# A change to a kernel

A Trainium2 kernel in raw Bass. Each change is traced through the code before it is run; then its result is given, and at the end why.

## The inputs

From the reference program:

~~~python
kernel_name = 'mk_seq_preln_d1_jaxref_r8_5cc6df'
_drawn_inputs = setup_inputs
def setup_inputs(seed: int=0):
    np.random.seed(seed)
    _w = jnp.asarray
    def _L0_attn_setup():
        import jax, jax.numpy as jnp
        import numpy as np
        HEADS = 16
        DIM_HEAD = 64
        ROT_DIM = 32
        SCALE = DIM_HEAD ** (-0.5)
        def _rope(x):
            n = x.shape[2]
            inv_freq = 1.0 / 10000.0 ** (jnp.arange(0, ROT_DIM, 2, dtype=jnp.float32) / ROT_DIM)
            ang = jnp.arange(n, dtype=jnp.float32)[:, None] * inv_freq[None, :]
            cos, sin = (jnp.cos(ang), jnp.sin(ang))
            x_rot, x_pass = (x[..., :ROT_DIM], x[..., ROT_DIM:])
            x1 = x_rot[..., 0::2]
            x2 = x_rot[..., 1::2]
            y1 = x1 * cos - x2 * sin
            y2 = x2 * cos + x1 * sin
            y = jnp.stack([y1, y2], axis=-1).reshape(x_rot.shape)
            return jnp.concatenate([y, x_pass], axis=-1)
        key = jax.random.key(seed)
        ks = jax.random.split(key, 5)
        b, n, d = (4, 256, 128)
        inner = HEADS * DIM_HEAD
        return {'queries': jax.random.normal(ks[0], (b, n, d), jnp.float32), 'Wq': jax.random.normal(ks[1], (d, inner), jnp.float32) * d ** (-0.5), 'Wkv': jax.random.normal(ks[2], (d, 2 * inner), jnp.float32) * d ** (-0.5), 'Wout': jax.random.normal(ks[3], (inner, d), jnp.float32) * inner ** (-0.5), 'bout': jnp.zeros((d,), jnp.float32)}
    _L0_attn_in = _L0_attn_setup()
    def _L0_ffn_setup():
        import jax, jax.numpy as jnp
        import numpy as np
        D_MODEL, D_FF, RANK = (128, 512, 32)
        B, S = (4, 512)
        key = jax.random.key(seed)
        ks = jax.random.split(key, 7)
        return {'x': jax.random.normal(ks[0], (B, S, D_MODEL), dtype=jnp.float32), 'U1': jax.random.normal(ks[1], (D_MODEL, RANK), dtype=jnp.float32) * 0.02, 'V1': jax.random.normal(ks[2], (RANK, D_FF), dtype=jnp.float32) * 0.02, 'b1': jnp.zeros((D_FF,), dtype=jnp.float32), 'U2': jax.random.normal(ks[3], (D_FF, RANK), dtype=jnp.float32) * 0.02, 'V2': jax.random.normal(ks[4], (RANK, D_MODEL), dtype=jnp.float32) * 0.02, 'b2': jnp.zeros((D_MODEL,), dtype=jnp.float32)}
    _L0_ffn_in = _L0_ffn_setup()
    _d = {'L0_attn_queries': _L0_attn_in['queries'], 'L0_attn_Wq': _L0_attn_in['Wq'], 'L0_attn_Wkv': _L0_attn_in['Wkv'], 'L0_attn_Wout': _L0_attn_in['Wout'], 'L0_attn_bout': _L0_attn_in['bout'], 'L0_ffn_U1': _L0_ffn_in['U1'], 'L0_ffn_V1': _L0_ffn_in['V1'], 'L0_ffn_b1': _L0_ffn_in['b1'], 'L0_ffn_U2': _L0_ffn_in['U2'], 'L0_ffn_V2': _L0_ffn_in['V2'], 'L0_ffn_b2': _L0_ffn_in['b2']}
    _x0 = _d['L0_attn_queries']
    _d['L0_attn_queries'] = jax.random.normal(jax.random.fold_in(jax.random.key(seed), 1), (4, 1024, 128), dtype=_x0.dtype)
    del _x0
    return _d
def setup_inputs(seed=0):
    import zlib
    import numpy as np
    out = dict(_drawn_inputs(seed))
    spreads = {'L0_attn_bout': (0.0, 0.1), 'L0_ffn_b1': (0.0, 0.8), 'L0_ffn_b2': (0.0, 0.336)}
    factors = {'L0_ffn_U1': 8.0, 'L0_ffn_V1': 8.0, 'L0_ffn_U2': 8.0, 'L0_ffn_V2': 8.0}
    for name, (base, spread) in spreads.items():
        noise = np.random.default_rng([zlib.crc32(name.encode()), seed]).standard_normal(out[name].shape)
        drawn = base * np.exp(spread * noise) if base else spread * noise
        out[name] = jnp.asarray(drawn.astype(out[name].dtype))
    for name, factor in factors.items():
        out[name] = (out[name] * factor).astype(out[name].dtype)
    return out
~~~

## The kernel

This version passes the check below. Parts that the changes do not touch are left out, as marked.

~~~python
from contextlib import ExitStack
import numpy as np
import concourse.bass as bass
from concourse import mybir
from concourse.alu_op_type import AluOpType as ALU
ACT = mybir.ActivationFunctionType
AX = mybir.AxisListType.X
F32, F16 = mybir.dt.float32, mybir.dt.float16
B, N, D = 4, 1024, 128
HEADS, DH, ROT = 16, 64, 32
FF, RANK = 512, 32
P = 128
TILES = B * N // P
KT = N // P
GH = 4
GROUPS = B * HEADS // GH
GPB = HEADS // GH
STEPS = GH * KT
HALF = N // 2
WSCALE = 16.0
MSCALE = 4096.0
EXP_SCALE = DH ** -0.5 / (WSCALE * WSCALE)
EPS = 1e-5
HAND = 4 * 16
ROWS = 2 * 16
PV_LAG = 4
LEAD = 12
SLOTS = 8
SPREAD = 4 * 16
CHUNK = 4
FC = TILES // CHUNK
EARLY = (B - 1) * KT // CHUNK
PRE_CHUNKS = KT // CHUNK
QK_TILES = [(w, c, t) for w in "qk" for c in range(2) for t in ("rot", "pass")]
PROJ = QK_TILES + [("v", 0, c) for c in range(2)]
QK_AT = (0, 2, 4, 7, 8, 10, 12, 14)
V_AT = {16: (1, 0), 17: (1, 1), 24: (0, 0), 26: (0, 1)}
DEN_AT = {6: 1, 20: 0}
INVERT_AT = {9: 1, 23: 0}
NORM_AT = {15: 1, 25: 0}
OUT_AT = {18: (1, 0), 22: (1, 1), 28: (0, 0), 30: (0, 1)}
SUM_AT = {7: 0, 1: 1, 3: 2}
STATS_AT = {2: 2, 4: 3}
APPLY_AT = (1, 3, 5, 7, 9, 11)
BIAS_AT = (13, 15, 17, 19, 21, 23)
TURN_X0_AT = (6, 18, 21, 22, 25, 27)
TURN_X_AT = (4, 7, 8, 10, 12, 14)
DOWN_AT = (19, 21, 23, 24, 26, 29)
LATE_BIAS_AT = (14, 16, 18, 20, 22, 24)
HAND_ORDER = [("qk", 3), ("max", 1), ("sums", 1), ("inverse", 1), ("spread", 1), ("max", 2), ("qk", 0),
              ("qk", 1), ("sums", 0), ("max", 3), ("inverse", 0), ("spread", 0), ("qk", 2), ("max", 4)]
def tiles_of(first, last):
    out = []
    for t in range(STEPS):
        if t in QK_AT and not last:
            out.append((t, "proj", QK_TILES[QK_AT.index(t)]))
        if t in V_AT and not (last and V_AT[t][0] == 0):
            out.append((t, "proj", ("v",) + V_AT[t]))
        if first and t in TURN_X0_AT:
            out.append((t, "turn_x", (0, PRE_CHUNKS + TURN_X0_AT.index(t))))
        if last and t in TURN_X_AT:
            out.append((t, "turn_x", (1, TURN_X_AT.index(t))))
        if last and t in DOWN_AT:
            out.append((t, "down", DOWN_AT.index(t)))
        if t in DEN_AT and not (first and DEN_AT[t]):
            out.append((t, "den", DEN_AT[t]))
        if t in OUT_AT and not (first and OUT_AT[t][0]):
            out.append((t, "out", OUT_AT[t]))
    return out
PRE_TILES = len(PROJ)
FIRST_TILES = len(tiles_of(True, False))
MID_TILES = len(tiles_of(False, False))
class Iteration:
    def __init__(self, i, first=False, last=False):
        self.i, self.first, self.last = i, first, last
        self.tiles = tiles_of(first, last)
        self.tile0 = PRE_TILES if first else PRE_TILES + FIRST_TILES + (i - 1) * MID_TILES
    def step(self, t):
        return self.i * STEPS + t
    def pair(self, back):
        return self.i * 2 - back
    def at(self, t):
        return [(n, tile[1], tile[2]) for n, tile in enumerate(self.tiles) if tile[0] == t]
def build(nc, x_d, wq_d, wkv_d, wout_d, bout_d, u1_d, v1_d, b1_d, u2_d, v2_d, b2_d, rope_d, ident_d, out_d):
    with ExitStack() as ctx:
        def sb(name, shape, dt):
            return ctx.enter_context(nc.sbuf_tensor(name, shape, dt))
        def pb(name, shape, dt):
            return ctx.enter_context(nc.psum_tensor(name, shape, dt))
        def sem(name):
            return ctx.enter_context(nc.semaphore(name))
        den_d = nc.dram_tensor("den", (4, HALF), F32, kind="Internal").ap()
        X = sb("X", [P, TILES, D], F32)
        XT = sb("XT", [P, 2, B * N], F16)
        WQK = sb("WQK", [P, 2, 2, 2, HEADS * ROT], F16)
        WV = sb("WV", [P, 2, HEADS * DH], F16)
        WO = sb("WO", [P, HEADS // 2, D], F32)
        ROPE = sb("ROPE", [P, 2, N], F32)
        IDENT = sb("IDENT", [P, P], F32)
        BO = sb("BO", [P, D], F32)
        B2 = sb("B2", [P, D], F32)
        B1 = sb("B1", [P, FF // P], F32)
        B1R = sb("B1R", [FF // P, P], F32)
        U1 = sb("U1", [P, RANK], F32)
        V1 = sb("V1", [3 * RANK, FF], F32)
        U2 = sb("U2", [P, FF // P, RANK], F32)
        V2 = sb("V2", [4 * RANK, D], F32)
        U1P = sb("U1P", [P, 2, 3, RANK], F16)
        V1P = sb("V1P", [3 * RANK, FF], F16)
        WRAW = sb("WRAW", [P, 3, HEADS * DH], F32)
        QK = sb("QK", [P, GH, 4, N], F16)
        KHL = QK[:, :, 0, :]
        KMH = QK[:, :, 1, :]
        QHH = QK[:, :, 2, :]
        QML = QK[:, :, 3, :]
        V = sb("V", [P, GH, KT * DH], F32)
        STAGE = sb("STAGE", [P, 4, 2, N], F16)
        HIGH, LOW = {"k": STAGE[:, 1], "q": STAGE[:, 2]}, {"k": STAGE[:, 0], "q": STAGE[:, 3]}
        T1 = sb("T1", [P, 512], F32)
        T2 = sb("T2", [P, 512], F32)
        YR = sb("YR", [P, 512], F32)
        PF = sb("PF", [P, SLOTS, N], F32)
        SA = sb("SA", [P, 2, N], F32)
        SUM = sb("SUM", [P, 2, N], F32)
        ONES = sb("ONES", [P, 32], F32)
        DS = sb("DS", [P, HALF], F32)
        RT = sb("RT", [P, 16], F32)
        RI = sb("RI", [P, 16], F32)
        RB = sb("RB", [P, 2, HALF], F32)
        OS = sb("OS", [P, 2, 2, HALF], F32)
        MX = sb("MX", [P, 2, KT], F32)
        MN = sb("MN", [P, 2, KT], F16)
        ST = sb("ST", [P, TILES, 6], F32)
        MV = sb("MV", [P, TILES, 2], F32)
        VE = sb("VE", [P, TILES], F32)
        MINUS_HALF = sb("MINUS_HALF", [P, TILES], F32)
        RSTD = sb("RSTD", [P, TILES], F32)
        XN = PF[:, :, :].rearrange("p a (t d) -> p (a t) d", d=D)
        XN2 = WRAW[:, :, :].rearrange("p a (t d) -> p (a t) d", d=D)
        DOWN = STAGE[:, 0:2, :, :].rearrange("p a b c -> p (a b c)")
        H = [QK[:, h, :, :].rearrange("p a b -> p (a b)").bitcast(F32) for h in range(2)]
        QT = QK[:, 3, :, :].rearrange("p a b -> p (a b)").bitcast(F32)
        S = pb("S", [P, N], F32)
        M = pb("M", [P, 2, N], F32)
        O = pb("O", [P, HALF], F32)
        T = pb("TILE", [P, 512], F32)
        HB = [M[:, side, z * 512:(z + 1) * 512] for side in range(2) for z in range(2)]
        OB = [O[:, :], S[:, 0:512]]
        TB = [T[:, :], S[:, 512:1024]]
        FIRST_UNITS = [M[:, 0, :], M[:, 1, :], S[:, :]]
# ... lines 151 to 173 left out
        SMALL = 12 * 16
        def wait(e, s, value):
            if not (isinstance(value, int) and value <= 0):
                e.wait_ge(s, value)
        def freed(kind, args, it):
            if kind == "proj":
                w, c, t = args
                g = it.i + 1
                if t == "rot":
                    return rot_read, g * 4 + "qk".index(w) * 2 + c + 1
                if t == "pass":
# ... lines 185 to 193 left out
        def before(it, n):
            if n >= 1:
                return it.tiles[n - 1][1:], it
            if it.first:
                return ("proj", PROJ[-1]), Iteration(-1)
            prev = Iteration(it.i - 1) if not (isinstance(it.i, int) and it.i == 1) else Iteration(0, first=True)
            return prev.tiles[-1][1:], prev
        def rows_of(nth):
            return (nth * KT, (nth + 1) * KT) if nth < B else ((nth - B) * CHUNK, (nth - B + 1) * CHUNK)
        def normalised(phase, t):
            if phase == 0:
                return XN[:, t, :] if t < KT else XN2[:, t - KT, :]
            return XN2[:, t, :] if t < EARLY * CHUNK else XN[:, t - EARLY * CHUNK, :]
        def ln_stats(e, nth):
            if nth < B:
                e.wait_ge(x_in[nth], 16)
            for t in range(*rows_of(nth)):
                bs = e.bn_stats(ST[:, t, :], X[:, t, :])
            bs.then_inc(stats, 1)
        def ln_aggr(e, nth):
            t0, t1 = rows_of(nth)
            e.wait_ge(stats, nth + 1)
            for t in range(t0, t1):
                ba = e.bn_aggr(MV[:, t, :], ST[:, t, :])
            ba.then_inc(aggr, 1)
            e.wait_ge(aggr, nth + 1)
            e.tensor_scalar(VE[:, t0:t1], MV[:, t0:t1, 1], EPS, None, ALU.add).then_inc(var_eps, 1)
        def ln_rstd(e, nth):
            t0, t1 = rows_of(nth)
            e.wait_ge(var_eps, nth + 1)
            e.tensor_tensor(RSTD[:, t0:t1], VE[:, t0:t1], MINUS_HALF[:, t0:t1], ALU.pow).then_inc(rstd, 1)
        def ln_apply(e, phase, c):
            e.wait_ge(rstd, (B + c if phase else c * CHUNK // KT) + 1)
            for t in range(CHUNK * c, CHUNK * c + CHUNK):
                ts = e.tensor_scalar(normalised(phase, t), X[:, t, :], MV[:, t, 0:1], RSTD[:, t:t + 1],
                                     ALU.subtract, ALU.mult)
            ts.then_inc((xn_made, f_xn)[phase], 1)
        def pool_apply(e, c):
            e.wait_ge(rstd, c * CHUNK // KT + 1)
            t0, at = CHUNK * c, CHUNK * c - KT
            xn = XN2[:, at:at + CHUNK, :]
            mean, scale = MV[:, t0:t0 + CHUNK, 0:1], RSTD[:, t0:t0 + CHUNK, None]
            e.tensor_tensor(xn, X[:, t0:t0 + CHUNK, :], mean.broadcast_to([P, CHUNK, D]),
                            ALU.subtract).then_inc(centred, 1)
            e.wait_ge(centred, c - PRE_CHUNKS + 1)
            e.tensor_tensor(xn, xn, scale.broadcast_to([P, CHUNK, D]), ALU.mult).then_inc(xn_made, 1)
        def proj_tile(e, args, g, bank):
# ... lines 241 to 244 left out
            if w == "v":
                cols = bass.ds((gi * GH + 2 * c) * DH, 2 * DH)
                for r in range(4):
                    rows = bass.ds(b * N + (4 * t + r) * P, P)
                    for n, (xp, wp) in enumerate(((0, 0), (0, 1), (1, 0))):
                        mm = e.matmul(bank[:, r * P:(r + 1) * P], XT[:, xp, rows], WV[:, wp, cols],
                                      start=(n == 0), stop=(n == 2))
            else:
                rows, cols = bass.ds(b * N + c * 512, 512), bass.ds(gi * GH * ROT, GH * ROT)
                kind = ("rot", "pass").index(t)
                for n, (xp, wp) in enumerate(((0, 0), (0, 1), (1, 0))):
                    mm = e.matmul(bank, WQK[:, "qk".index(w), wp, kind, cols], XT[:, xp, rows],
                                  start=(n == 0), stop=(n == 2))
            mm.then_inc(tile_made, 1)
        def den_tile(e, q, bank):
            e.wait_ge(summed, 6 * q + 6)
            for hh in range(2):
                for z in range(2):
                    s = 2 * hh + z
                    mm = e.matmul(bank[32 * s:32 * s + 32, :], ONES[:, :], SUM[:, hh, z * HALF:(z + 1) * HALF],
                                  start=True, stop=True)
            mm.then_inc(tile_made, 1)
        def out_tile(e, q, parity, pair, z, bank):
            e.wait_ge(normed, q + 1)
            for j in range(4):
                mm = e.matmul(bank[:, j * P:(j + 1) * P], OS[:, parity, z, j * P:(j + 1) * P], WO[:, pair, :],
                              start=True, stop=True)
            mm.then_inc(tile_made, 1)
        def turn_x_tile(e, phase, c, bank):
            e.wait_ge((xn_made, f_xn)[phase], c + 1)
            for j in range(CHUNK):
                mm = e.transpose(bank[:, j * P:(j + 1) * P], normalised(phase, CHUNK * c + j), IDENT[:, :])
            mm.then_inc(tile_made, 1)
        def down_tile(e, c, bank):
            if c == 0:
                e.wait_ge(f_w_lo, 4)
            e.wait_ge(f_xt_lo, c + 1)
            rows = slice(c * 512, (c + 1) * 512)
            for n, (wp, xp) in enumerate(((0, 0), (1, 0), (0, 1))):
                mm = e.matmul(bank[0:3 * RANK, :], U1P[:, wp, :, :].rearrange("p a r -> p (a r)"),
                              XT[:, xp, rows], start=(n == 0), stop=(n == 2))
            mm.then_inc(tile_made, 1)
        def pe_tiles(e, it, t):
            for n, kind, args in it.at(t):
                (kind0, args0), it0 = before(it, n)
                e.wait_ge(*freed(kind0, args0, it0))
                if kind == "proj":
                    proj_tile(e, args, it.i + 1, T[:, :])
                elif kind == "turn_x":
                    turn_x_tile(e, *args, T[:, :])
                elif kind == "down":
                    down_tile(e, args, T[:, :])
                elif kind == "den":
                    den_tile(e, it.pair(args), T[:, :])
                else:
                    back, z = args
                    out_tile(e, it.pair(back), back, ((it.i - back) % GPB) * 2 + back, z, T[:, :])
        def pe_scores(e, it, t):
            n, h, kt = it.step(t), t // KT, t % KT
            keys = slice(kt * P, (kt + 1) * P)
            if kt == 0:
                e.wait_ge(max_row, ROWS * (it.i * GH + h + 1))
            for z in range(2):
                rows = slice(z * HALF, (z + 1) * HALF)
                wait(e, exped, 2 * n + z - 1)
                e.matmul(S[:, rows], KHL[:, h, keys], QHH[:, h, rows], start=True, stop=False)
                e.matmul(S[:, rows], KMH[:, h, keys], QML[:, h, rows],
                         start=False, stop=True).then_inc(scored, 1)
        def pe_values(e, n, head, t, fills):
            h, kt = t // KT, t % KT
            if kt == 0:
                wait(e, o_copied, head)
                e.wait_ge(v_made, 4 * fills + 2 * (h // 2) + 2)
            e.wait_ge(exped, 2 * n + 2)
            for z in range(2):
                mm = e.matmul(O[DH * z:DH * z + DH, :], V[:, h, kt * DH:(kt + 1) * DH],
                              PF[:, t % SLOTS, z * HALF:(z + 1) * HALF], start=(kt == 0), stop=(kt == KT - 1),
                              skip_group_check=True)
            mm.then_inc(pv_done, 1)
        def pe_unit(e, u, place, q, bank):
            first = q // 4 * HALF + q % 4
            queries = slice(first, first + HALF - q % 4, 4)
            for c in range(2):
                rows, keys = slice(DH * c, DH * c + DH), slice(c * 512, (c + 1) * 512)
                mm = e.matmul(bank[:, keys], QHH[rows, place, queries], (KHL, KMH)[c][rows, place, keys],
                              start=True, stop=True)
            mm.then_inc(unit_made, 1)
        def pe_next_unit(e, it, u):
            place, q = (u // KT) % GH, u % KT
            if q == 0:
                e.wait_ge(handed[place], HAND * (it.i + u // STEPS + 1))
            e.wait_ge(max_read, it.step(u) - 1)
            pe_unit(e, it.step(u), place, q, M[:, u % 2, :])
        def pe_step(e, it, t):
            u = t + LEAD
            if t % 2 == 0:
                for back in (t - PV_LAG, t - PV_LAG + 1):
                    if back >= 0:
                        pe_values(e, it.step(back), it.i * GH + back // KT, back, it.i)
                    elif not it.first:
                        pe_values(e, it.step(back), it.i * GH - 1, back + STEPS, it.i - 1)
                if not (it.last and u >= STEPS):
                    pe_next_unit(e, it, u)
                    pe_next_unit(e, it, u + 1)
            pe_scores(e, it, t)
            pe_tiles(e, it, t)
        def act_tile(e, kind, args, made, g, bank):
            if kind == "proj" and args[2] == "pass":
                w, c, _ = args
                e.wait_ge(tile_made, made)
                if w == "q" and c == 0:
                    for h in range(GH):
                        wait(e, handed[h], HAND * g)
                e.activation(HIGH[w][:, 1, c * 512:(c + 1) * 512], bank, ACT.Copy).then_inc(pass_hi, 1)
            elif kind == "proj" and args[0] == "v":
                p, c = args[1:]
                e.wait_ge(tile_made, made)
                if c == 0:
                    wait(e, pv_done, (g - 1) * STEPS + (0 if p else 2 * KT))
                dst = V[:, 2 * p:2 * p + 2, :].rearrange("p h (t d) -> p t h d", d=DH)[:, 4 * c:4 * c + 4, :, :]
                src = bank.rearrange("p (t h d) -> p t h d", t=4, d=DH)
                e.activation(dst, src, ACT.Copy, scale=1.0 / WSCALE).then_inc(v_made, 1)
        def act_rot(e, args, g):
            w, c, _ = args
            nth = "qk".index(w) * 2 + c
            e.wait_ge(rot_sum, g * 4 + nth + 1)
            if nth == 0:
                for h in range(GH):
                    wait(e, handed[h], HAND * g)
            e.activation(HIGH[w][:, 0, c * 512:(c + 1) * 512], YR[:, :], ACT.Copy).then_inc(rot_hi, 1)
        def act_turn_x(e, phase, c, made, bank):
            e.wait_ge(tile_made, made)
            e.activation(XT[:, 0, c * 512:(c + 1) * 512], bank,
                         ACT.Copy).then_inc((xt_hi, f_xt_hi)[phase], 1)
        def act_down(e, c, made, bank):
            e.wait_ge(tile_made, made)
            if c == 0:
                for h in range(GH):
                    e.wait_ge(handed[h], HAND * GROUPS)
            e.activation(DOWN[0:3 * RANK, c * 512:(c + 1) * 512], bank[0:3 * RANK, :],
                         ACT.Copy).then_inc(f_down_hi, 1)
        def act_den(e, q, made, bank):
            e.wait_ge(tile_made, made)
            wait(e, den_turned, SPREAD * q)
            e.activation(DS[:, :], bank, ACT.Copy).then_inc(den_copied, 1)
        def act_tiles(e, it, t):
            for n, kind, args in it.at(t):
                made, bank = it.tile0 + n + 1, T[:, :]
                if kind == "proj":
                    act_tile(e, kind, args, made, it.i + 1, bank)
                elif kind == "turn_x":
                    act_turn_x(e, *args, made, bank)
                elif kind == "down":
                    act_down(e, args, made, bank)
                elif kind == "den":
                    act_den(e, it.pair(args), made, bank)
            for n, kind, args in it.at(t - 3):
                if kind == "proj" and args[2] == "rot":
                    act_rot(e, args, it.i + 1)
        def act_copy_out(e, head, h):
            rows = slice(DH * (h % 2), DH * (h % 2) + DH)
            e.wait_ge(pv_done, KT * (head + 1))
            wait(e, added, head - h % 2 - 2)
            for z in range(2):
                cp = e.activation(OS[rows, h // 2, z, :], O[DH * z:DH * z + DH, :], ACT.Copy)
            cp.then_inc(o_copied, 1)
        def act_max(e, head, place):
            e.wait_ge(max_read, KT * (head + 1))
            wait(e, max_row, ROWS * (head - 1))
            e.activation(MN[:, place % 2, :], MX[:, place % 2, :], ACT.Copy, scale=-1.0 / MSCALE).then_inc(max_found, 1)
        def act_step(e, it, t):
            n, h, kt = it.step(t), t // KT, t % KT
            if kt == 2 and (not it.first or h > 0):
                act_copy_out(e, it.i * GH + h - 1, (h - 1) % GH)
            for z in range(2):
                e.wait_ge(scored, 2 * n + z + 1)
                if z == 0:
                    wait(e, pv_done, n - SLOTS + 1)
                    wait(e, two_summed, (it.i * GH + h - 1) * (KT // 2) + kt // 2 + 1)
                e.activation(PF[:, t % SLOTS, z * HALF:(z + 1) * HALF], S[:, z * HALF:(z + 1) * HALF], ACT.Exp,
                             scale=EXP_SCALE).then_inc(exped, 1)
            act_tiles(e, it, t)
            u = t + LEAD - 2
            if u % KT == KT - 1 and not (it.last and u >= STEPS):
                act_max(e, it.i * GH + u // KT, (u // KT) % GH)
        def dve_tile(e, kind, args, made, g, bank):
            w, c, t = args
            if w == "v":
                return
            nth = "qk".index(w) * 2 + c
            cols = slice(c * 512, (c + 1) * 512)
            if t == "rot":
                e.wait_ge(tile_made, made)
                wait(e, rot_sum, g * 4 + nth)
                e.tensor_tensor(T1[:, :], bank, ROPE[:, 0, cols], ALU.mult)
                e.stream_shuffle(T2[:, :], bank, [lane ^ 1 for lane in range(32)]).then_inc(rot_read, 1)
            elif t == "pass":
                e.wait_ge(pass_hi, g * 4 + nth + 1)
                e.tensor_tensor(LOW[w][:, 1, cols], bank, HIGH[w][:, 1, cols], ALU.subtract).then_inc(pass_lo, 1)
        def dve_add(e, xs, bank):
            e.tensor_tensor(xs, bank.rearrange("p (t d) -> p t d", d=D), xs, ALU.add).then_inc(added, 1)
        def dve_tiles(e, it, t):
            for n, kind, args in it.at(t):
                made, bank = it.tile0 + n + 1, T[:, :]
                if kind == "proj":
                    dve_tile(e, kind, args, made, it.i + 1, bank)
                elif kind == "turn_x":
                    dve_turn_x(e, *args, bank)
                elif kind == "down":
                    dve_down(e, args, bank)
                elif kind == "out":
                    back, z = args
                    b = (it.i - back) // GPB
                    e.wait_ge(tile_made, made)
                    dve_add(e, X[:, bass.ds(b * KT + z * 4, 4), :], bank)
        def dve_turn_x(e, phase, c, bank):
            cols = slice(c * 512, (c + 1) * 512)
            e.wait_ge((xt_hi, f_xt_hi)[phase], c + 1)
            e.tensor_tensor(XT[:, 1, cols], bank, XT[:, 0, cols],
                            ALU.subtract).then_inc((xt_lo, f_xt_lo)[phase], 1)
        def dve_down(e, c, bank):
            mid = DOWN[RANK:2 * RANK, c * 512:(c + 1) * 512]
            e.wait_ge(f_down_hi, c + 1)
            e.tensor_tensor(mid, bank[RANK:2 * RANK, :], mid, ALU.subtract).then_inc(f_down_lo, 1)
        def dve_first(e, t):
            if t in STATS_AT:
                ln_stats(e, STATS_AT[t])
            if t - 1 in STATS_AT:
                ln_aggr(e, STATS_AT[t - 1])
        def dve_last(e, t):
            if t // 2 < EARLY:
                if t % 2 == 0:
                    ln_stats(e, B + t // 2)
                else:
                    ln_aggr(e, B + t // 2)
            if t % 2 == 1 and 1 <= t // 2 <= EARLY:
                ln_apply(e, 1, t // 2 - 1)
        def split_ff_weights(e):
            e.wait_ge(small_in, SMALL)
            for r in range(3):
                e.tensor_scalar(U1P[:, 0, r, :], U1[:, :], WSCALE, None, ALU.mult).then_inc(f_w_hi, 1)
            e.tensor_scalar(V1P[:, :], V1[:, :], WSCALE, None, ALU.mult).then_inc(f_w_hi, 1)
            e.wait_ge(f_w_hi, 4)
            for r in range(3):
                e.scalar_tensor_tensor(U1P[:, 1, r, :], U1[:, :], WSCALE, U1P[:, 0, r, :], ALU.mult,
                                       ALU.subtract).then_inc(f_w_lo, 1)
            low = V1P[2 * RANK:3 * RANK, :]
            e.scalar_tensor_tensor(low, V1[2 * RANK:3 * RANK, :], WSCALE, low, ALU.mult,
                                   ALU.subtract).then_inc(f_w_lo, 1)
        def dve_max(e, u, head, place, q, bank):
            e.wait_ge(unit_made, u + 1)
            if q == 0:
                wait(e, max_found, head - 1)
            e.tensor_reduce(MX[:, place % 2, q:q + 1], bank, AX, ALU.max).then_inc(max_read, 1)
        def dve_sum(e, head, h, part):
            e.wait_ge(two_summed, head * (KT // 2) + part + 2)
            if part == 0:
                wait(e, den_copied, head // 2)
                e.tensor_tensor(SUM[:, h % 2, :], SA[:, 0, :], SA[:, 1, :], ALU.add).then_inc(summed, 1)
            else:
                e.wait_ge(summed, 3 * head + part)
                e.tensor_tensor(SUM[:, h % 2, :], SUM[:, h % 2, :], SA[:, part - 1, :], ALU.add).then_inc(summed, 1)
        def dve_invert(e, q):
            e.wait_ge(den_turned, SPREAD * (q + 1))
            wait(e, inverse_turned, 16 * q)
            e.reciprocal(RI[:, :], RT[:, :]).then_inc(inverted, 1)
        def dve_norm(e, q, parity):
            e.wait_ge(spread_in, SPREAD * (q + 1))
            e.wait_ge(o_copied, 2 * q + 2)
            e.tensor_tensor(OS[:, parity, :, :], OS[:, parity, :, :], RB[:, :, :], ALU.mult).then_inc(normed, 1)
        def dve_step(e, it, t):
            u = t + LEAD
            h, kt = t // KT, t % KT
            if t % 2 == 0 and not (it.last and u >= STEPS):
                for v in (u, u + 1):
                    dve_max(e, it.step(v), it.i * GH + v // KT, (v // KT) % GH, v % KT, M[:, v % 2, :])
            dve_tiles(e, it, t)
            if it.first:
                dve_first(e, t)
            if it.last:
                dve_last(e, t)
            if t in INVERT_AT and not (it.first and INVERT_AT[t]):
                dve_invert(e, it.pair(INVERT_AT[t]))
            if kt in SUM_AT and SUM_AT[kt] == 0:
                dve_sum(e, it.i * GH + h, h, 0)
            elif kt in SUM_AT and (not it.first or h > 0):
                dve_sum(e, it.i * GH + h - 1, (h - 1) % GH, SUM_AT[kt])
            if t in NORM_AT and not (it.first and NORM_AT[t]):
                dve_norm(e, it.pair(NORM_AT[t]), NORM_AT[t])
        def rot_add(e, args, g):
            w, c, _ = args
            nth = g * 4 + "qk".index(w) * 2 + c
            e.wait_ge(rot_read, nth + 1)
            e.tensor_tensor(T2[:, :], T2[:, :], ROPE[:, 1, c * 512:(c + 1) * 512], ALU.mult).then_inc(rot_parts, 1)
            e.wait_ge(rot_parts, nth + 1)
            wait(e, rot_lo, nth)
            e.tensor_tensor(YR[:, :], T1[:, :], T2[:, :], ALU.add).then_inc(rot_sum, 1)
        def rot_low(e, args, g):
            w, c, _ = args
            nth = "qk".index(w) * 2 + c
            cols = slice(c * 512, (c + 1) * 512)
            e.wait_ge(rot_hi, g * 4 + nth + 1)
            e.tensor_tensor(LOW[w][:, 0, cols], YR[:, :], HIGH[w][:, 0, cols], ALU.subtract).then_inc(rot_lo, 1)
        def pool_bias(e, phase, c):
            e.wait_ge((xn_made, f_xn)[phase], c + 1)
            xs = X[:, CHUNK * c:CHUNK * c + CHUNK, :]
            e.tensor_tensor(xs, xs, (BO, B2)[phase][:, None, :].broadcast_to([P, CHUNK, D]),
                            ALU.add).then_inc((bias_in, f_bias)[phase], 1)
        def pool_sum(e, t, pair, free):
            e.wait_ge(exped, 4 * pair + 4)
            wait(e, summed, free)
            e.tensor_tensor(SA[:, (t // 2) % 2, :], PF[:, t % SLOTS, :], PF[:, t % SLOTS + 1, :],
                            ALU.add).then_inc(two_summed, 1)
        def pool_step(e, it, t):
            if it.last and t % 2 == 0 and 1 <= t // 2 <= EARLY:
                ln_rstd(e, B + t // 2 - 1)
            for n, kind, args in it.at(t - 4):
                if kind == "proj" and args[2] == "rot":
                    rot_low(e, args, it.i + 1)
            for n, kind, args in it.at(t - 1):
                if kind == "proj" and args[2] == "rot":
                    rot_add(e, args, it.i + 1)
            if t % 2 == 0 and (not it.first or t > 0) and not (it.last and t == STEPS - 2):
                back = t - 2
                head, part = it.i * GH + back // KT, (back % KT) // 2
                pool_sum(e, back % STEPS, it.i * (STEPS // 2) + back // 2, 3 * head + (-1, 0, 1, 1)[part])
            if it.first and t - 2 in STATS_AT:
                ln_rstd(e, STATS_AT[t - 2])
            if t in APPLY_AT and it.first:
                pool_apply(e, PRE_CHUNKS + APPLY_AT.index(t))
            if it.first and t in BIAS_AT:
                pool_bias(e, 0, PRE_CHUNKS + BIAS_AT.index(t))
            if it.last and t in LATE_BIAS_AT:
                pool_bias(e, 1, LATE_BIAS_AT.index(t))
        def hand_over(sp, h):
            rows = slice(32 * h, 32 * h + 32)
            for t in range(2):
                top, low = slice(32 * t, 32 * t + 32), slice(DH + 32 * t, DH + 32 * t + 32)
                sp.dma_start(QK[top, h, 0:3:2, :], STAGE[rows, 1:3, t, :]).then_inc(handed[h], 16)
                sp.dma_start(QK[low, h, 0:4, :], STAGE[rows, 0:4, t, :]).then_inc(handed[h], 16)
        def max_over(sp, head, place):
            sp.wait_ge(max_found, head + 1)
            wait(sp, scored, head * 16 - 48)
            for z in range(2):
                row = QML[0:1, place, z * HALF:(z + 1) * HALF].rearrange("o (p t) -> o p t", t=4)
                sp.dma_start(row, MN[:, place % 2, 4 * z:4 * z + 4]).then_inc(max_row, 16)
        def den_over(sp, what, q):
            if what == "sums":
                sp.wait_ge(den_copied, q + 1)
                for s in range(4):
                    row = DS[32 * s:32 * s + 1, :].rearrange("o (p t) -> o p t", t=16)
                    sp.dma_start(RT[32 * s:32 * s + 32, :], row).then_inc(den_turned, 16)
            elif what == "inverse":
                sp.wait_ge(inverted, q + 1)
                sp.dma_start(den_d.rearrange("s (p t) -> (s p) t", t=16), RI[:, :]).then_inc(inverse_turned, 16)
            else:
                sp.wait_ge(inverse_turned, 16 * (q + 1))
                for s in range(4):
                    hh, z = s // 2, s % 2
                    sp.dma_start(RB[DH * hh:DH * hh + DH, z, :],
                                 den_d[s:s + 1, :].broadcast_to([DH, HALF])).then_inc(spread_in, 16)
        def sp_iteration(sp, it):
            for what, h in HAND_ORDER:
                if what == "max":
                    if not (it.last and h == GH):
                        max_over(sp, it.i * GH + h, h % GH)
                    continue
                if what in ("sums", "inverse", "spread"):
                    if not (it.first and h):
                        den_over(sp, what, it.pair(h))
                    continue
                if (it.first if h == GH - 1 else it.last):
                    continue
                if h == 0:
                    sp.wait_ge(rot_lo, (it.i + 1) * 4 + 4)
                    sp.wait_ge(pass_lo, (it.i + 1) * 4 + 4)
                sp.wait_ge(scored, (it.i - (h == GH - 1)) * 64 + 16 * h + 16)
                hand_over(sp, h)
        block = ctx.enter_context(nc.Block())
        def loop(e, body):
            body(e, Iteration(0, first=True))
            with e.Fori(1, GROUPS - 1) as i:
                body(e, Iteration(i))
            body(e, Iteration(GROUPS - 1, last=True))
        END = GROUPS * STEPS
        PAIRS = GROUPS * 2
        lastit = Iteration(GROUPS - 1, last=True)
        tail0 = lastit.tile0 + len(lastit.tiles)
        @block.sync
        def _(sp):
            xr = x_d.rearrange("b (t p) d -> p (b t) d", p=P)
            sp.dma_start(X[:, 0:KT, :], xr[:, 0:KT, :]).then_inc(x_in[0], 16)
            sp.dma_start(IDENT[:, :], ident_d).then_inc(rope_in, 16)
            sp.dma_start(WRAW[:, 1:3, :], wkv_d.rearrange("p (a n) -> p a n", a=2)).then_inc(w_in, 16)
# ... lines 639 to 655 left out
        def _(pool):
# ... lines 657 to 664 left out
            for args in PROJ:
                if args[2] == "rot":
                    rot_low(pool, args, 0)
            ln_rstd(pool, 1)
# ... lines 669 to 671 left out
            def body(e, it):
                for t in range(STEPS):
                    pool_step(e, it, t)
            loop(pool, body)
# ... lines 676 to 680 left out
        def _(act):
# ... lines 682 to 691 left out
            def w_part(w):
                if w < 2:
                    src = WRAW[:, w, :].rearrange("p (h d) -> p h d", d=DH)
                    for kind, d0 in ((0, 0), (1, ROT)):
                        act.activation(WQK[:, w, 0, kind, :].rearrange("p (h d) -> p h d", d=ROT),
                                       src[:, :, d0:d0 + ROT], ACT.Copy, scale=WSCALE).then_inc(w_hi, 1)
                else:
                    act.activation(WV[:, 0, :], WRAW[:, 2, :], ACT.Copy, scale=WSCALE).then_inc(w_hi, 1)
            def xt_part(c):
                act.wait_ge(xt_made, c + 1)
                act.activation(XT[:, 0, c * 512:(c + 1) * 512], HB[c],
                               ACT.Copy).then_inc(xt_hi, 1)
# ... lines 704 to 708 left out
            for n, args in enumerate(PROJ):
                act_tile(act, "proj", args, n + 1, 0, TB[n % 2])
                if args[2] == "pass":
                    act_rot(act, args, 0)
            act.wait_ge(b1_turned, 1)
            act.activation(B1[:, :], M[:, 0, 0:FF // P], ACT.Copy).then_inc(b1_copied, 1)
            act_max(act, 0, 0)
            def body(e, it):
                for t in range(STEPS):
                    act_step(e, it, t)
            loop(act, body)
            def gelu(c):
                wait(act, f_q, c - 1)
                for f in range(FF // P):
                    act.wait_ge(f_h, 4 * c + f + 1)
                    act.activation(H[c % 2][:, f * 512:(f + 1) * 512], HB[f], ACT.Gelu_apprx_tanh,
                                   bias=B1[:, f:f + 1], scale=1.0 / (WSCALE * WSCALE)).then_inc(f_gelu, 1)
            def q_copy(c):
                act.wait_ge(f_q, c + 1)
                wait(act, f_y, c - 3)
                act.activation(QT[:, (c % 4) * 512:(c % 4 + 1) * 512],
                               OB[c % 2], ACT.Copy).then_inc(f_qt, 1)
# ... lines 731 to 745 left out
        def _(pe):
# ... lines 747 to 754 left out
            for n, args in enumerate(PROJ):
                w, c, t = args
                if w == "v":
                    pe.wait_ge(w_lo, 5)
                else:
                    pe.wait_ge(w_lo, 2 * "qk".index(w) + (t == "pass") + 1)
                if n >= 2:
                    pe.wait_ge(*freed("proj", PROJ[n - 2], pre))
                proj_tile(pe, args, 0, TB[n % 2])
            pe.wait_ge(small_in, SMALL)
# ... lines 765 to 773 left out
            def body(e, it):
                for t in range(STEPS):
                    if it.first and OUT_AT.get(t) == (0, 0):
                        e.wait_ge(wo_in, 16)
                    pe_step(e, it, t)
            loop(pe, body)
            def up(c):
                pe.wait_ge(f_down_lo, c + 1)
                for f in range(FF // P):
                    wait(pe, f_gelu, 4 * (c - 1) + f + 1)
                    pe.matmul(HB[f], V1P[:, f * P:(f + 1) * P], DOWN[0:3 * RANK, c * 512:(c + 1) * 512],
                              start=True, stop=True).then_inc(f_h, 1)
            def down2(c):
                if c == 0:
                    pe.wait_ge(o_copied, GROUPS * GH)
                wait(pe, f_qt, c - 1)
                for f in range(FF // P):
                    pe.wait_ge(f_gelu, 4 * c + f + 1)
                    mm = pe.matmul(OB[c % 2][f * RANK:(f + 1) * RANK, :],
                                   U2[:, f, :], H[c % 2][:, f * 512:(f + 1) * 512], start=True, stop=True)
                mm.then_inc(f_q, 1)
            def up2(c):
# ... lines 796 to 802 left out
                elif c < FC - 1:
                    pe.wait_ge(f_down_lo, FC if c % 2 else EARLY + 1)
                else:
                    pe.wait_ge(f_out, c - 1)
                for j in range(CHUNK):
                    at = (c % 4) * 512 + j * P
                    mm = pe.matmul(TB[c % 2][:, j * P:(j + 1) * P], QT[:, at:at + P], V2[:, :],
                                   start=True, stop=True)
                mm.then_inc(f_y, 1)
            def last_den():
# ... lines 813 to 816 left out
                for part in range(1 + KT // 2):
                    for s in range(4):
                        hh, z = s // 2, s % 2
                        half = slice(z * HALF, (z + 1) * HALF)
                        if part and not hh:
                            continue
                        source = PF[:, SLOTS - KT // 2 + part - 1, half] if part else SUM[:, hh, half]
                        mm = pe.matmul(T[32 * s:32 * s + 32, :], ONES[:, :], source, start=(part == 0),
                                       stop=(part == KT // 2 or not hh), skip_group_check=True)
                mm.then_inc(tile_made, 1)
            def spread_inverse():
                pe.wait_ge(inverted, PAIRS)
                for z in range(2):
                    for hh in range(2):
                        row = 32 * (2 * hh + z)
                        mm = pe.matmul(TB[z][DH * hh:DH * hh + DH, :], IDENT[:, row:row + 1].broadcast_to([P, DH]),
                                       DS[:, :], start=True, stop=True, skip_group_check=True)
                mm.then_inc(inverse_spread, 1)
            def late_turn(late):
                pe.wait_ge(f_out, late - 3)
                turn_x_tile(pe, 1, late, TB[late % 2])
            def late_down(late):
                if late % 2 == 0:
                    pe.wait_ge(f_out, EARLY - 1)
                down_tile(pe, late, TB[late % 2])
            pe.wait_ge(max_read, END)
            up(0)
            last_den()
            for back in range(STEPS - PV_LAG, STEPS):
                pe_values(pe, END - STEPS + back, GROUPS * GH - 1, back, GROUPS - 1)
            up(1)
            spread_inverse()
# ... lines 849 to 870 left out
        def _(dve):
            def xt_part(c):
                dve.wait_ge(xt_hi, c + 1)
                cols = slice(c * 512, (c + 1) * 512)
                dve.tensor_tensor(XT[:, 1, cols], HB[c], XT[:, 0, cols],
                                  ALU.subtract).then_inc(xt_lo, 1)
# ... lines 877 to 893 left out
            for n, args in enumerate(PROJ):
                dve_tile(dve, "proj", args, n + 1, 0, TB[n % 2])
                if args[2] == "rot":
                    rot_add(dve, args, 0)
            split_ff_weights(dve)
# ... lines 899 to 902 left out
            def body(e, it):
                for t in range(STEPS):
                    if it.first and OUT_AT.get(t) == (0, 0):
                        e.wait_ge(bias_in, PRE_CHUNKS)
                    dve_step(e, it, t)
                if it.first:
                    e.wait_ge(bias_in, FC)
            loop(dve, body)
            def result(c):
                dve.wait_ge(f_bias, c + 1)
                dve.wait_ge(f_y, c + 1)
                xs = X[:, CHUNK * c:CHUNK * c + CHUNK, :]
                dve.tensor_tensor(xs, TB[c % 2].rearrange("p (t d) -> p t d", d=D), xs, ALU.add).then_inc(f_out, 1)
# ... lines 916 to 946 left out
def rope_table():
    inv = np.float32(1.0) / np.float32(10000.0) ** (np.arange(0, ROT, 2, dtype=np.float32) / np.float32(ROT))
    ang = np.arange(N, dtype=np.float32)[:, None] * inv[None, :]
    both = [np.tile(np.repeat(f(ang).T, 2, axis=0), (GH, 1)) for f in (np.cos, np.sin)]
    both[1][0::2] *= np.float32(-1.0)
    return np.ascontiguousarray(np.concatenate(both, axis=1).astype(np.float32))
ROPE_TABLE = rope_table()
IDENTITY = np.eye(P, dtype=np.float32)
_INS = ["L0_attn_queries", "L0_attn_Wq", "L0_attn_Wkv", "L0_attn_Wout", "L0_attn_bout", "L0_ffn_U1", "L0_ffn_V1",
        "L0_ffn_b1", "L0_ffn_U2", "L0_ffn_V2", "L0_ffn_b2"]
def kernel(**inputs):
    import concourse.bacc as bacc
    from concourse.bass_utils import run_bass_kernel_spmd
    nc = bacc.Bacc("TRN2", target_bir_lowering=False, num_devices=1)
    arrays = {f"in_{n}": np.ascontiguousarray(inputs[n]) for n in _INS}
    arrays["in_rope"], arrays["in_ident"] = ROPE_TABLE, IDENTITY
    args = [nc.dram_tensor(n, a.shape, mybir.dt.from_np(a.dtype), kind="ExternalInput").ap() for n, a in arrays.items()]
    args.append(nc.dram_tensor("out", (B, N, D), F32, kind="ExternalOutput").ap())
    build(nc, *args)
    r = run_bass_kernel_spmd(nc, [arrays], core_ids=[0])
    return r.results[0]["out"]
~~~

## The check

Each version is built for the chip and then run in the instruction-level simulator with its race detector on. The run must end, and the outputs must be finite and agree with the reference within bounds. A version can fail by a data race, a semaphore race, a deadlock, NaN or inf, wrong values, a read of memory that it has not written, or a refusal by the build. The simulator fills memory that was never written with NaN and refuses most reads of bytes that still belong to an earlier tile.

## Change 1, to the kernel above

~~~diff
--- before.py
+++ after.py
@@ -33,25 +33,26 @@
 PRE_CHUNKS = KT // CHUNK
 QK_TILES = [(w, c, t) for w in "qk" for c in range(2) for t in ("rot", "pass")]
 PROJ = QK_TILES + [("v", 0, c) for c in range(2)]
-QK_AT = (0, 2, 4, 7, 8, 10, 12, 14)
-V_AT = {16: (1, 0), 17: (1, 1), 24: (0, 0), 26: (0, 1)}
-DEN_AT = {6: 1, 20: 0}
+BETWEEN = -0.5
+QK_AT = (0 + BETWEEN, 2, 4 + BETWEEN, 6, 8 + BETWEEN, 10, 12 + BETWEEN, 14)
+V_AT = {8: (1, 0), 12: (1, 1), 24: (0, 0), 28: (0, 1)}
+DEN_AT = {4: 1, 20: 0}
 INVERT_AT = {9: 1, 23: 0}
 NORM_AT = {15: 1, 25: 0}
-OUT_AT = {18: (1, 0), 22: (1, 1), 28: (0, 0), 30: (0, 1)}
+OUT_AT = {18: (1, 0), 22: (1, 1), 26: (0, 0), 30: (0, 1)}
 SUM_AT = {7: 0, 1: 1, 3: 2}
 STATS_AT = {2: 2, 4: 3}
 APPLY_AT = (1, 3, 5, 7, 9, 11)
 BIAS_AT = (13, 15, 17, 19, 21, 23)
-TURN_X0_AT = (6, 18, 21, 22, 25, 27)
-TURN_X_AT = (4, 7, 8, 10, 12, 14)
-DOWN_AT = (19, 21, 23, 24, 26, 29)
+TURN_X0_AT = (16 + BETWEEN, 18, 20 + BETWEEN, 22, 24 + BETWEEN, 28 + BETWEEN)
+TURN_X_AT = (4 + BETWEEN, 6, 8 + BETWEEN, 10, 12 + BETWEEN, 14)
+DOWN_AT = (16 + BETWEEN, 20 + BETWEEN, 24 + BETWEEN, 24, 28 + BETWEEN, 28)
 LATE_BIAS_AT = (14, 16, 18, 20, 22, 24)
 HAND_ORDER = [("qk", 3), ("max", 1), ("sums", 1), ("inverse", 1), ("spread", 1), ("max", 2), ("qk", 0),
               ("qk", 1), ("sums", 0), ("max", 3), ("inverse", 0), ("spread", 0), ("qk", 2), ("max", 4)]
 def tiles_of(first, last):
     out = []
-    for t in range(STEPS):
+    for t in (n / 2 if n % 2 else n // 2 for n in range(-1, 2 * STEPS)):
         if t in QK_AT and not last:
             out.append((t, "proj", QK_TILES[QK_AT.index(t)]))
         if t in V_AT and not (last and V_AT[t][0] == 0):
@@ -337,12 +338,15 @@
             pe_unit(e, it.step(u), place, q, M[:, u % 2, :])
         def pe_step(e, it, t):
             u = t + LEAD
-            if t % 2 == 0:
-                for back in (t - PV_LAG, t - PV_LAG + 1):
+            if t % 4 == 0:
+                for back in range(t - PV_LAG, t):
+                    if back == t - PV_LAG + 2:
+                        pe_tiles(e, it, t + BETWEEN)
                     if back >= 0:
                         pe_values(e, it.step(back), it.i * GH + back // KT, back, it.i)
                     elif not it.first:
                         pe_values(e, it.step(back), it.i * GH - 1, back + STEPS, it.i - 1)
+            if t % 2 == 0:
                 if not (it.last and u >= STEPS):
                     pe_next_unit(e, it, u)
                     pe_next_unit(e, it, u + 1)
@@ -398,9 +402,6 @@
                     act_down(e, args, made, bank)
                 elif kind == "den":
                     act_den(e, it.pair(args), made, bank)
-            for n, kind, args in it.at(t - 3):
-                if kind == "proj" and args[2] == "rot":
-                    act_rot(e, args, it.i + 1)
         def act_copy_out(e, head, h):
             rows = slice(DH * (h % 2), DH * (h % 2) + DH)
             e.wait_ge(pv_done, KT * (head + 1))
@@ -414,6 +415,7 @@
             e.activation(MN[:, place % 2, :], MX[:, place % 2, :], ACT.Copy, scale=-1.0 / MSCALE).then_inc(max_found, 1)
         def act_step(e, it, t):
             n, h, kt = it.step(t), t // KT, t % KT
+            act_tiles(e, it, t + BETWEEN)
             if kt == 2 and (not it.first or h > 0):
                 act_copy_out(e, it.i * GH + h - 1, (h - 1) % GH)
             for z in range(2):
@@ -424,6 +426,9 @@
                 e.activation(PF[:, t % SLOTS, z * HALF:(z + 1) * HALF], S[:, z * HALF:(z + 1) * HALF], ACT.Exp,
                              scale=EXP_SCALE).then_inc(exped, 1)
             act_tiles(e, it, t)
+            for n, kind, args in it.at(t - 3 + BETWEEN):
+                if kind == "proj" and args[2] == "rot":
+                    act_rot(e, args, it.i + 1)
             u = t + LEAD - 2
             if u % KT == KT - 1 and not (it.last and u >= STEPS):
                 act_max(e, it.i * GH + u // KT, (u // KT) % GH)
@@ -515,6 +520,7 @@
         def dve_step(e, it, t):
             u = t + LEAD
             h, kt = t // KT, t % KT
+            dve_tiles(e, it, t + BETWEEN)
             if t % 2 == 0 and not (it.last and u >= STEPS):
                 for v in (u, u + 1):
                     dve_max(e, it.step(v), it.i * GH + v // KT, (v // KT) % GH, v % KT, M[:, v % 2, :])
@@ -558,10 +564,10 @@
         def pool_step(e, it, t):
             if it.last and t % 2 == 0 and 1 <= t // 2 <= EARLY:
                 ln_rstd(e, B + t // 2 - 1)
-            for n, kind, args in it.at(t - 4):
+            for n, kind, args in it.at(t - 4 + BETWEEN):
                 if kind == "proj" and args[2] == "rot":
                     rot_low(e, args, it.i + 1)
-            for n, kind, args in it.at(t - 1):
+            for n, kind, args in it.at(t + BETWEEN):
                 if kind == "proj" and args[2] == "rot":
                     rot_add(e, args, it.i + 1)
             if t % 2 == 0 and (not it.first or t > 0) and not (it.last and t == STEPS - 2):
~~~

### Trace

1. The diff, in order.
 - Constants: `BETWEEN = -0.5`. New times: q/k projections -0.5, 2, 3.5, 6, 7.5, 10, 11.5, 14; V 8, 12, 24, 28; denominators 4, 20; out 18, 22, 26, 30; `turn_x` and `down` also move. All use PSUM bank `T`.
 - `tiles_of` walks half steps.
 - `pe_step`: values in fours at `t % 4 == 0`, with half-step tiles in the middle (`O`, `PF`, `pv_done`).
 - `act_tiles` loses `act_rot`. `act_step` runs half tiles first and `act_rot` at `t - 3 + BETWEEN`.
 - `dve_step` runs half tiles first.
 - `pool_step`: `rot_low` at `t - 4 + BETWEEN`, `rot_add` at `t + BETWEEN` (`YR`, `T1`, `T2`).

2. Is every tile issued once, in the same order everywhere? `n = -1` is odd under Python's modulus and gives -0.5; n = 63 gives 31.5. Every half time is 4k - 0.5: -0.5, 3.5, 7.5, up to 27.5. PE issues `t + BETWEEN` at t = 0, 4, ..., 28, so all are covered. The call sits at `back == t - PV_LAG + 2`, outside the `back >= 0` test, so it also runs at t = 0 of the first iteration. PE, ACT and DVE each take t - 0.5 before t, the list order. Halves are exact in floating point, so `tile[0] == t` matches. No two tiles of one iteration share a time: in the last one 23.5 and 24 are both `down`, and V at 24 and 28 is dropped. `tile0` comes from the same lists. `before` still finds `out (0,1)` at 30 as each iteration's last tile. Within a kind, q/k and V taken apart, the order is unchanged. `freed` is partly left out, but its printed arguments are kind, args and iteration, not the time.

3. Values. At t = 4, backs 0 to 3; at t = 8, 4 to 7; at t = 28, 24 to 27; the tail does 28 to 31 by `range(STEPS - PV_LAG, STEPS)`. At t = 0 of a later iteration, 28 to 31 of the previous one. None is lost or doubled. Slot reuse: ACT at n = 11 waits `pv_done >= 4`, reached at PE step 4. Values of step t-1 wait `exped` for t-1, whose scores were issued in an earlier PE step.

4. Does bank `O` get overwritten early? Head h's last value is at PE step 8h+8, and ACT copies it at 8h+10 after `pv_done >= KT * (head + 1)`. The next head begins at 8h+12 behind `wait(e, o_copied, head)`. PE at 8h+12 depends only on ACT steps up to 8h+11, and the copy depends only on values issued at 8h+8. No cycle, and the bank is protected.

5. Can a half tile lock PE against ACT or DVE? Take t = 4: PE issues values 0 and 1, tile 3.5, values 2 and 3, units, scores, den. ACT finishes the exp of step 3 before it looks at tile 3.5, and that exp needs only earlier scores. DVE takes 3.5 at the start of step 4, waiting for `rot_sum >= 4g + 1`, made by Pool in step 0. Den at 4 waits `summed >= 6q+6`, completed by DVE at step 3 from Pool's sum at step 0. DVE step 3 waits on no PE step 4 work. Tile 4's bank wait, `rot_read`, is met by DVE at the start of step 4. No cycle.

6. The rotary chain at g:
 - Tile -0.5: DVE step 0, Pool add step 0, ACT `act_rot` step 3, Pool low step 4.
 - Tile 3.5: DVE 4, add 4 (after the low in the same Pool step, meeting `rot_lo >= nth`), ACT 7, low 8.
 - Tile 11.5: DVE 12, add 12, ACT 15, low 16.

 `T1` and `T2` are protected by `wait(e, rot_sum, g * 4 + nth)`, `YR` by `rot_lo`, STAGE by the `handed` waits. Pool step 0 now blocks on DVE step 0 before its sum of steps 30 and 31. Could DVE need that sum first? DVE step 31 needs `two_summed` only to head*4+2, from Pool step 28, and step 1 needs +3, from step 30. The +4 is wanted at step 3. The order is consistent.

7. V moved eight steps earlier: does p = 1 destroy heads 2 and 3 still in use? ACT waits `pv_done >= (g-1)*STEPS`, which is 32i; PE reaches it at t = 0 of iteration i. The replacement is needed at PE step 20 with `v_made >= 4i+4`, made at ACT 8 and 12. For p = 0 at 24 the wait is 32i+16, reached at PE 16; c = 1 follows in the same ACT queue, and next use waits 4(i+1)+2. The group selection in `proj_tile` is partly left out; the `v_made` counts make p = 1 the current group's. In the last iteration that projection concerns batch 3 (`XT` chunks 6, 7), while the early `turn_x` writes chunks 0 to 5: disjoint.

8. Denominators and outputs. Den 0 stays at 20, after DVE's last sum at 19. Out (0,0) at 26 waits `normed`, from DVE step 25; that waits for SP's spread, fed by ACT's copy at 20 and DVE's reciprocal at 23. SP's intervening max 3 wants ACT step 21. None needs PE past 26. The `OUT_AT.get(t) == (0, 0)` guards for `wo_in` and `bias_in` follow to step 26. `OS` reuse: at ACT 26 `added >= 4i` is met by outs at 18 and 22. `SUM` reuse at DVE 7 and 23 waits `den_copied`, made at ACT 4 and 20.

9. First and last specials. First `turn_x` starts at 15.5, later than before, behind `xn_made`; Pool's applies run at 1 to 11. In the last iteration `ln_apply` for chunk c is at DVE 2c+3: 3, 5, 7, 9, 11, 13, each ahead of tiles 3.5, 6, 7.5, 10, 11.5, 14. `down` c = 0 at 15.5 finds `f_xt_lo` from tile 3.5. Its STAGE write waits `handed[h] >= HAND * GROUPS`; the last hand-over, place 3, opens that iteration on `scored >= 64i`. Chunk 5's transpose at 14 precedes its `down` at 28. At PE step 24, `down` c = 3 waits on `f_down_lo` for c = 2, handled by ACT and DVE at the start of their step 24, so PE is released.

10. Bank collisions on `T`. The Trainium skill says that two engines on one PSUM bank and quadrant at once is an error. Each PE write still follows `e.wait_ge(*freed(...))`; ACT's read precedes DVE's by `pass_hi`, `xt_hi`, `f_xt_hi` or `f_down_hi`. `S` keeps `exped >= 2n+z-1`, `M` keeps `max_read`. No operand form is new, so no legality question arises.

11. Weighing. No fault was met. The riskiest new access is the batch of four values against `O` and `PF`, closed by `wait(e, o_copied, head)` and `e.wait_ge(exped, 2 * n + 2)`; next is earlier V, closed by the `pv_done` wait. Residual doubt rests on the unprinted `freed` and tail lines. The forecast is a pass.

Verdict before the run: it passes the check (chance of passing: 88 in 100).

### Result

The version passed the check. It also gave the right result on a Trainium2 chip.

## Why change 1 passed

A near version deadlocked:

~~~text
DeadlockException: Deadlock detected!
simulate(): machine quiescent with 8 timeline(s) still parked — deadlock:
  Core 0: DVE waits for ACT, ACT waits for PE, PE waits for DVE.
  The program has branches, so an instruction said to be still to come may never run.
  Core 0: DVE is stuck at I-5071 (TensorTensor, kernel.py:508): den_copied (Sem145) is 1 and must be >= 2. ACT I-1274 (Activation, kernel.py:393) would add 1, but comes 1 instruction after I-5717, where ACT is stuck; 3 more instructions would add to it.
[cut]
~~~

From that version to this one:

~~~diff
--- before.py
+++ after.py
@@ -36,8 +36,8 @@
 BETWEEN = -0.5
 QK_AT = (0 + BETWEEN, 2, 4 + BETWEEN, 6, 8 + BETWEEN, 10, 12 + BETWEEN, 14)
-V_AT = {4: (1, 0), 12: (1, 1), 24: (0, 0), 28: (0, 1)}
-DEN_AT = {8: 1, 20: 0}
-INVERT_AT = {11: 1, 23: 0}
-NORM_AT = {16: 1, 25: 0}
+V_AT = {8: (1, 0), 12: (1, 1), 24: (0, 0), 28: (0, 1)}
+DEN_AT = {4: 1, 20: 0}
+INVERT_AT = {9: 1, 23: 0}
+NORM_AT = {15: 1, 25: 0}
 OUT_AT = {18: (1, 0), 22: (1, 1), 26: (0, 0), 30: (0, 1)}
 SUM_AT = {7: 0, 1: 1, 3: 2}
~~~

`DEN_AT` was the fragile place. In a middle iteration, DVE reaches `dve_sum(e, it.i * GH + h, h, 0)` at step 7. For head 4 this waits `den_copied` for head // 2 = 2, so pair 1 must already have left `SUM`.

In the near version pair 1's denominator was at 8, behind the rotary tile at 7.5. Both use bank `T`, and `e.wait_ge(*freed(kind0, args0, it0))` needs `rot_read`, which DVE gives only at the start of step 8. So DVE at step 7 waited for ACT's copy, ACT for PE (by the code, for the denominator tile), and PE for DVE (by the code, for `rot_read`). The message prints that ring and "den_copied (Sem145) is 1 and must be >= 2". ACT's and PE's semaphores are not named.

`DEN_AT = {4: 1, 20: 0}` breaks it. The tile ahead is now 3.5, read by DVE at the start of step 4. Its input wait, `summed` >= 12 for pair 1, is met at DVE step 3. ACT copies at step 4, before DVE's step 7. The V tile at 8 may wait for DVE's step 8, because no earlier DVE wait needs it. The kernel before the change had the denominator at 6, also ahead of step 7. The rule comes from the code's queue order and waits; the message shows the cycle.

The trace in hindsight. The forecast was right. Step 8 decided it with "`SUM` reuse at DVE 7 and 23 waits `den_copied`, made at ACT 4 and 20"; step 5 supplied the release of tile 3.5.

Step 4 is false in "depends only on ACT steps up to 8h+11". In the last iteration, with h = 2, PE step 28 issues `down` tiles 27.5 and 28 into `T`. The second must follow DVE's read of the first, which waits `f_down_hi` from ACT step 28. Its conclusion survives, since the head copy comes at step 26. Step 4's "the copy depends only on values issued at 8h+8" is false too: `act_copy_out` also has `wait(e, added, head - h % 2 - 2)`, which step 8 takes up for ACT 26. Step 5's "that exp needs only earlier scores" leaves out the exp's waits on `pv_done` and `two_summed`; both are met by earlier work. Step 7's "V moved eight steps earlier" fits only the tile that went from 16 to 8; the one at 17 moved five steps, to 12, and the one at 26 moved later, to 28.

Steps 2, 9 and 10 leaned on the partly unprinted `freed`, step 7 on `proj_tile`. The passing run settles those doubts for the simulator; the chip result was also right.

To carry over. When tiles sharing one PSUM bank are rescheduled, check each tile's copy against the earliest wait for it on the engine that must free the tile ahead. Here, the denominator had to be copied without needing DVE past its step 7 sum.
